# A change to a kernel

A Trainium2 kernel in raw Bass. Each change is traced through the code before it is run; then its result is given, and at the end why.

## The inputs

From the reference program:

~~~python
kernel_name = 'mk_gnn_ffn_d4_gnn_r64_d198d8'
~~~

The reference program's inputs, by name, type and shape:

~~~text
x: float32 [128, 768]
src: int32 [4224]
dst: int32 [4224]
edge_weight: float32 [4224]
L0_gnn_W1: float32 [768, 6144]
L0_gnn_a_src1: float32 [8, 768]
L0_gnn_a_dst1: float32 [8, 768]
L0_gnn_b1: float32 [6144]
L0_gnn_W2: float32 [6144, 768]
L0_gnn_a_src2: float32 [1, 768]
L0_gnn_a_dst2: float32 [1, 768]
L0_gnn_b2: float32 [768]
L0_ffn_v_w: float32 [768]
L0_ffn_v_b: float32 []
L0_ffn_gate_w: float32 [768, 8]
L0_ffn_gate_b: float32 [8]
L0_ffn_w1: float32 [8, 768, 48]
L0_ffn_b1: float32 [8, 48]
L0_ffn_w2: float32 [8, 48, 768]
L0_ffn_b2: float32 [8, 768]
L0_ffn_out_w: float32 [2, 768]
L0_ffn_out_b: float32 [768]
L0_ffn_bk_scale: float32 [768]
L1_gnn_W: float32 [768, 768]
L1_gnn_b: float32 [768]
L1_ffn_Wg: float32 [768, 4]
L1_ffn_bg: float32 [4]
L1_ffn_Wge: float32 [4, 768, 8]
L1_ffn_bge: float32 [4, 8]
L1_ffn_W1: float32 [32, 768, 48]
L1_ffn_b1: float32 [32, 48]
L1_ffn_W2: float32 [32, 48, 768]
L1_ffn_b2: float32 [32, 768]
L2_gnn_Wd: float32 [768, 24]
L2_gnn_bd: float32 [24]
L2_gnn_Wu: float32 [24, 768]
L2_gnn_bu: float32 [768]
L2_gnn_W1: float32 [768, 256]
L2_gnn_b1: float32 [256]
L2_gnn_W2: float32 [256, 768]
L2_gnn_b2: float32 [768]
L2_ffn_w_in: float32 [64, 768]
L2_ffn_g_in: float32 [768]
L2_ffn_w_out: float32 [768, 32]
L2_ffn_g_out: float32 [32]
L3_gnn_W1: float32 [768, 768]
L3_gnn_b1: float32 [768]
L3_gnn_W2: float32 [768, 768]
L3_gnn_b2: float32 [768]
L3_ffn_wq: float32 [768, 768]
L3_ffn_bq: float32 [768]
L3_ffn_wk: float32 [768, 768]
L3_ffn_bk: float32 [768]
L3_ffn_wv: float32 [768, 768]
L3_ffn_bv: float32 [768]
L3_ffn_wo: float32 [768, 768]
L3_ffn_bo: float32 [768]
L3_ffn_ln1_g: float32 [768]
L3_ffn_ln1_b: float32 [768]
L3_ffn_ln2_g: float32 [768]
L3_ffn_ln2_b: float32 [768]
L3_ffn_fc1_w: float32 [48, 768]
L3_ffn_fc1_b: float32 [48]
L3_ffn_fc2_w: float32 [768, 48]
L3_ffn_fc2_b: float32 [768]
L3_ffn_r_ln_g: float32 [768]
L3_ffn_r_ln_b: float32 [768]
L3_ffn_r_in_w: float32 [512, 768]
L3_ffn_r_in_b: float32 [512]
L3_ffn_r_o1_w: float32 [512, 1024]
L3_ffn_r_o1_b: float32 [512]
L3_ffn_r_o2_w: float32 [256, 512]
L3_ffn_r_o2_b: float32 [256]
L3_ffn_r_o3_w: float32 [4, 256]
L3_ffn_r_o3_b: float32 [4]
L3_ffn_lra_down: float32 [3, 256, 768]
L3_ffn_lra_up: float32 [3, 768, 256]
~~~

## The kernel

This version passes the check below. Parts that the changes do not touch are left out, as marked.

~~~python
import concourse.bass as bass
from concourse import mybir
from contextlib import ExitStack
F32 = mybir.dt.float32
BF16 = mybir.dt.bfloat16
I32 = mybir.dt.int32
ALU = mybir.AluOpType
ACT = mybir.ActivationFunctionType
AX = mybir.AxisListType
P = 128
D = 768
C = D // P
UNIT = C * D
# ... lines 14 to 17 left out
WIN = 512
# ... lines 19 to 40 left out
for _k in range(SLOTS):
    SLOT_AT.append(RING)
    RING += UNIT + {2: C * N36, 7: C * MLP}.get(_k, 0)
# ... lines 44 to 57 left out
    ROWS[_name] = (_at, _at + _n)
    _at += _n
NROWS = _at
UNITS = [
    [("l0_w1", 0, P, C * H0), ("l0_w2", C * H0, P, 3 * D)],
    [("l1_w", 0, P, UNIT)],
    [("l1f_w1a", 0, P, C * (N36 + D)), ("gatew1", 0, P, C * (N36 + D))],
    [("l1f_w1b", 0, P, UNIT)],
    [("l1f_w2a", 0, P, UNIT)],
    [("l1f_w2b", 0, P, UNIT)],
    [("l2_w1", 0, P, C * HID2), ("l2_w2", 1536, P, 2 * D), ("l2_win", 3072, P, C * 2 * BIT),
     ("l2_wd", 3456, P, C * DOWN), ("l2_wu", 3600, DOWN + 1, D)],
    [("l3_w1", 0, P, UNIT)],
    [("l3_w2", 0, P, UNIT)],
    [("r_in", 0, P, C * RHD), ("r_o2", 3072, P, 4 * RHD // 2), ("r_o3", 4096, P, 8)],
    [("wq", 0, P, UNIT)],
    [("r_o1", 0, P, 8 * RHD), ("fc1", 8 * RHD, P, C * MLP)],
    [("wk", 0, P, UNIT)],
    [("wv", 0, P, UNIT)],
    [("wo", 0, P, UNIT)],
    [("down", 0, P, C * (MLP + D))],
    [("up", 0, P, UNIT)],
]
FIRST_SLOT = 0
(U_L0, U_L1, U_L1W1A, U_L1W1B, U_L1W2A, U_L1W2B, U_L2, U_L3A, U_L3B, U_RIN, U_Q, U_RO1, U_K, U_V,
 U_O, U_DOWN, U_UP) = range(len(UNITS))
def build(nc, a, out):
    ctx = ExitStack()
    with ctx:
        def sb(name, shape, dt=F32):
            return ctx.enter_context(nc.sbuf_tensor(name, shape, dt))
        def sem(name):
            return ctx.enter_context(nc.semaphore(name))
        ring = sb("ring", [P, RING])
        x = sb("x", [P, D])
        xb = sb("xb", [P, D])
        xn = sb("xn", [P, D])
        xT = sb("xT", [P, C, P])
        g1 = sb("g1", [P, D])
        g2 = sb("g2", [P, D])
        g3 = sb("g3", [P, D])
        g4 = sb("g4", [P, D])
# ... lines 100 to 107 stand in the diff
        count = sb("count", [P, P])
        absent = sb("absent", [P, P])
        adj1T = sb("adj1T", [P, P])
        adj2T = sb("adj2T", [P, P])
        att = sb("att", [P, 2, P])
        attnT = sb("attnT", [P, 2, P])
        alpha = sb("alpha", [P, 2, 2])
        soft = sb("soft", [P, 4])
        stats = sb("stats", [P, 2, 6])
        thirds = sb("thirds", [P, 3, 6])
        mv = sb("mv", [P, 2])
        var = sb("var", [P, 1])
        rstd = sb("rstd", [P, 1])
        mhalf2 = sb("mhalf2", [P, 2])
        mhalf = mhalf2[:, 0:1]
        ones = sb("ones", [P, P])
        gatew = sb("gatew", [P, C * (E0 + 1)])
        lin = sb("lin", [P, 40])
        tk = sb("tk", [P, 5, 32])
        tks = sb("tks", [P, 2, 4])
        desc = sb("desc", [P, E1N])
        comb = sb("comb", [P, 44])
        identb = sb("identb", [P, P], BF16)
        combT = sb("combT", [P, P])
        cells = sb("cells", [P, 128])
        bias1 = sb("bias1", [P, 2])
        zT = sb("zT", [P, P])
        idx = sb("idx", [P, 2, EC], I32)
        idxb = sb("idxb", [P, 2, EC], BF16)
        ew = sb("ew", [P, 2, EC])
        ewb = sb("ewb", [P, 3, EC], BF16)
        ps = ctx.enter_context(nc.psum_tensor("ps", [P, 8 * WIN], F32))
        def bank(n, w=WIN, off=0, rows_=P):
            return ps[0:rows_, n * WIN + off:n * WIN + off + w]
        def head_psum(par):
            return ps[:, 0:D] if par == 0 else ps[:, WIN + 256:WIN + 256 + D]
        def score_ps(at):
            return ps[:, at * P:(at + 1) * P] if at < 10 else ps[:, (at + 2) * P:(at + 3) * P]
        def hat_at(c):
            return bank(4 + c // 2, P, c % 2 * P) if c < 5 else bank(7, P)
        ident = shiftm[:, P:2 * P]
        def slot_part(k, lo=0, hi=UNIT, parts=P):
            return ring[0:parts, SLOT_AT[k] + lo:SLOT_AT[k] + hi]
        scratch = slot_part(4, 0, 4 * UNIT).bitcast(BF16)
# ... lines 152 to 155 left out
        iotai = slot_part(7, UNIT - P, UNIT).bitcast(I32)
# ... lines 157 to 159 left out
        w_out_q = g3[0:BIT, 256:640].bitcast(BF16)
# ... lines 161 to 163 left out
        S = {}
# ... lines 165 to 168 left out
        for name in ("x_in w1_second_in w1_first0_in w1_first1_in w1_first2_in w1_first3_in w1_first4_in cols_in graph_in small_in avec_in w1_in0 w1_in1 w2_in0 w2_in1 w2_used hprod "
                     "h_rows alpha_ready score_sum negmax exped "
# ... lines 171 to 176 left out
        for u, parts in enumerate(UNITS):
            slot = (FIRST_SLOT + u) % SLOTS
            filled[slot] += 16 * len(parts)
# ... lines 180 to 182 left out
        def unit(u, name, rearr=None, **kw):
            slot = landed[u][0]
            for part, c0, parts, n in UNITS[u]:
                if part == name:
                    v = slot_part(slot, c0, c0 + n, parts)
# ... lines 188 to 203 left out
        fold_row = tk[0:2].rearrange("p a b -> p (a b)")[:, 0:MLP]
        fold_rows, mlp = att[:, 0, 0:2 * MLP], att[:, 1, :]
        fc2T = h1[:, 0:C * (MLP + 1)]
        lower, upper = slice(0, MLP + 1), slice(64, 64 + MLP + 1)
        woT, wo_mid = h1[:, 512:512 + C * BIT], h1[0:2 * BIT, D:D + EVEN]
        y_two = g1[:, 2 * P:2 * P + 2 * BIT]
        gate, y = g1[:, BIT:2 * BIT], g1[:, 3 * BIT:4 * BIT]
        mean_rows = h2[:, 0:RHD]
        third_at = (0, 2 * WIN, WIN)
        def node_psum(n):
            return bank(6 + n, EVEN, 128 * n)
        def early_T(c):
            return bank((4, 5, 0)[c // 2], P, c % 2 * P)
        def bits_T(n, w=D // 4, off=0):
            return bank(4 + n, w, off)
        def bit_psum(n, off=0):
            return bank(1, n, off)
        def rank_psum(n):
            return bank((7, 3)[n], EVEN)
        def even(at, n):
            return bank(at + n, EVEN)
        adj_scaled, adj1T_scaled = adj2T, absent[:]
        wuT, up_first = attnT[:].rearrange("p a b -> p (a b)")[:, 0:C * (DOWN + 1)], att[0:DOWN + 1].rearrange("p a b -> p (a b)")
        def col(name, i=None, n=1):
            lo, hi = COLS[name]
            return cols[:, lo:hi] if i is None else cols[:, lo + i:lo + i + n]
        def row(name):
            lo, hi = ROWS[name]
            return rows[:, lo:hi]
        def wait(eng, name, value):
            if value >= 1:
                eng.wait_ge(s(name), value)
        used = {name: 0 for name in ("dve_step", "pool_step", "act_step")}
        def chained(eng, name, ins):
            used[name] += 1
            ins.then_inc(S[name], 1)
            eng.wait_ge(S[name], used[name])
        def first_chunk(c):
            return f"w1_first{c}_in" if c < C - 1 else "w1_in0"
        block = ctx.enter_context(nc.Block())
        def broadcast_row(src, n):
            return src.rearrange("(o n) -> o n", o=1).broadcast_to([P, n])
# ... lines 246 to 252 stand in the diff
                    sp.wait_ge(S["hprod"], h - 1)
                sp.dma_start(slot_part(par), a["gat_w1"][bass.ds(h, 1)].rearrange("o p n -> (o p) n")) \
                    .then_inc(S[f"w1_in{par}"], 16)
            def load_w2(h, par):
                if h >= 2:
                    sp.wait_ge(S["w2_used"], h - 1)
                sp.dma_start(slot_part(2 + par), a["gat_w2"][bass.ds(h, 1)].rearrange("o p n -> (o p) n")) \
                    .then_inc(S[f"w2_in{par}"], 16)
            def load_step(h, par):
                load_w1(h + 1, 1 - par)
                load_avec(h)
                load_w2(h - 1, 1 - par)
            def load_unit(u):
                slot = landed[u][0]
                for name, c0, parts, n in UNITS[u]:
                    to, of = slot_part(slot, c0, c0 + n, parts), a[name]
                    if name in SHARED:
                        lo, hi = SHARED[name]
                        to = to.rearrange("p (c n) -> p c n", c=C)[:, :, lo:hi]
                        of = of.rearrange("p (c n) -> p c n", c=C)
                    sp.dma_start(to, of).then_inc(S[f"slot{slot}_in"], 16)
            sp.dma_start(x[:], a["x"]).then_inc(S["x_in"], 16)
            w1_0 = a["gat_w1"][0:1].rearrange("o p n -> (o p) n")
            for c in range(C):
                sp.dma_start(slot_part(0, c * D, (c + 1) * D), w1_0[:, c * D:(c + 1) * D]).then_inc(S[first_chunk(c)], 16)
            half = UNIT // 2
            w1_1 = a["gat_w1"][1:2].rearrange("o p n -> (o p) n")
# ... lines 280 to 286 stand in the diff
            sp.wait_ge(S["hprod"], 7)
            load_unit(0)
            load_w2(7, 1)
            load_avec(8)
            for u in (U_L1, U_L1W1A, U_L1W1B, U_L2, U_L1W2A, U_L1W2B, *range(U_L3A, len(UNITS))):
                if u == U_L1:
                    sp.wait_ge(S["hprod"], 8)
                if u == U_L1W1A:
                    sp.wait_ge(S["w2_used"], 7)
                if u == U_L1W1B:
                    sp.wait_ge(S["hprod"], 9)
                if u == U_L2:
                    sp.wait_ge(s("edges_summed"), 1)
                if u >= SLOTS:
                    sp.wait_ge(s(released[u - SLOTS][0]), released[u - SLOTS][1])
                if u - SLOTS == U_L2:
                    sp.wait_ge(s("w_quantised"), 1)
                load_unit(u)
            for n, (lo, hi) in enumerate(HALVES):
                sp.wait_ge(s("result_ready"), n + 1)
                sp.dma_start(out[:, lo:hi], xb[:, lo:hi]).then_inc(S["out_done"], 16)
            sp.wait_ge(S["out_done"], 32)
        @block.gpsimd
        def _(pool):
            def link(ins):
                chained(pool, "pool_step", ins)
            def inverse_root(k, root=rstd[:], of=var[:], half=mhalf):
                pool.wait_ge(s("var_ready"), k)
                pool.tensor_tensor(root, of, half, ALU.pow).then_inc(s("rstd_ready"), 1)
            link(pool.memset(mhalf2[:], -0.5))
            pool.memset(shiftm[:], 0.0).then_inc(S["pool_step"], 1)
            used["pool_step"] += 1
            pool.wait_ge(S["pool_step"], used["pool_step"])
            pool.affine_select(out=shiftm[:], in_=shiftm[:], compare_op=ALU.not_equal, fill=1.0, base=P,
                               pattern=[[-1, 3 * P]], channel_multiplier=1).then_inc(s("constants"), 1)
            inverse_root(1)
            pool.wait_ge(s("constants"), 1)
            pool.tensor_copy(identb[:], ident).then_inc(s("constants"), 1)
            link(pool.iota(iotai, [[1, P]], base=0, channel_multiplier=0))
            pool.tensor_copy(iotab, iotai).then_inc(s("constants"), 1)
            pool.memset(ones[:], 1.0).then_inc(s("constants"), 1)
            pool.memset(zT[:], 1.0).then_inc(s("constants"), 1)
            steps8 = tk[:, 0, 0:E1N].bitcast(I32)
# ... lines 330 to 352 left out
            pool.wait_ge(S["x_in"], 16)
            pool.tensor_tensor(xb[:], x[:], row0[:], ALU.add).then_inc(s("xb_ready"), 1)
            pool.wait_ge(S["elu_ready"], 8)
            link(pool.memset(g1[0:11, :], 1.0))
            pool.dma_start(g1[8:11, :], a["bk_scale"].rearrange("(o n) -> o n", o=1).broadcast_to([3, D])) \
# ... lines 358 to 360 left out
            pool.wait_ge(S["alpha_ready"], 9)
            link(pool.memset(g3[:], 0.0))
# ... lines 363 to 373 left out
            pool.tensor_tensor(g3[0:11, :], g2[0:11, :], g1[0:11, :], ALU.mult).then_inc(s("tail_ready"), 1)
            inverse_root(2)
            load_row(avec[:], "l1_b1", 2 * D)
# ... lines 377 to 380 left out
            residual_bias(2, row1[:])
            load_row(row0[:], "g_in")
            pool.dma_start(g4[0:BIT, :], a["l2_wout"]).then_inc(s("in_wout"), 16)
            pool.wait_ge(S["xb_ready"], 2)
            load_row(row1[:], "l2_b2")
# ... lines 386 to 388 left out
            residual_bias(4, row1[:])
            pool.wait_ge(s("hid_ready"), 5)
            load_row(avec[:, 0:D], "l3_b1")
            load_row(avec[:, D:2 * D], "bv")
            pool.wait_ge(S["xb_ready"], 3)
            load_row(row1[:], "l3_b2")
# ... lines 395 to 398 left out
            pool.dma_start(row0[lower, :], a["fc2"]).then_inc(s("in_fc2"), 16)
            pool.dma_start(row0[upper, EVEN:D], a["fc2"][:, EVEN:D]).then_inc(s("in_fc2"), 16)
            inverse_root(8)
            pool.wait_ge(s("in_l3_b2"), 16)
            residual_bias(6, row1[:])
            inverse_root(10, both_root, both_var, mhalf2[:])
            load_row(avec[:, 0:D], "bo")
            inverse_root(11)
        @block.scalar
        def _(act):
            def copy(dst, src):
                return nc.scalar.activation(dst, src, ACT.Copy)
            def link(ins):
                chained(act, "act_step", ins)
# ... lines 413 to 417 left out
            def affine_T(name, dst, vectors, signal):
                for value, chunks in ((1, (0, 1)), (3, (4,))):
                    act.wait_ge(s(name), value)
                    for c in chunks:
                        last = nc.scalar.activation(dst[:, c * P:(c + 1) * P], hat_at(c), ACT.Identity,
                                                    bias=col(vectors + "_b", c), scale=col(vectors + "_g", c))
                    last.then_inc(s(signal + "_outer"), 1)
            def head_rows(h, par):
                wait(act, "hprod", h + 1)
                if h >= 2:
                    wait(act, "agg_ready", h - 1)
                    wait(act, "alpha_ready", h - 1)
                copy(h1[:, par * D:(par + 1) * D], head_psum(par)).then_inc(S["h_rows"], 1)
            def head_exp(h):
                wait(act, "negmax", h + 1)
                nc.scalar.activation(att[:, 0, :], att[:, 1, :], ACT.Exp, bias=soft[:, 1:2]) \
                    .then_inc(S["exped"], 1)
            def head_attnT(h, par):
                wait(act, "attnT_ps", h + 1)
                copy(attnT[:, par, :], bank(7, P, 384)).then_inc(S["attnT_ready"], 1)
            def head_elu(h):
                wait(act, "z_neg", h + 1)
# ... lines 440 to 456 left out
            act.dma_start(row0[:], broadcast_row(a["gat_b2"], D)).then_inc(S["small_in"], 16)
            act.dma_start(row1[:], broadcast_row(a["l1_b"], D)).then_inc(S["small_in"], 16)
# ... lines 459 to 524 left out
            copy(g3[:, 0:HID2], bank(2, HID2)).then_inc(s("l2_copied"), 1)
# ... lines 526 to 558 left out
            for part in (lower, upper):
                copy(row1[part, 0:EVEN], ps[part, 2 * WIN:2 * WIN + EVEN]).then_inc(s("mlp_copied"), 1)
# ... lines 561 to 601 left out
            for k, lo, hi in ((1, EVEN, 512), (2, 512, D)):
                nc.scalar.activation(g4[:, lo:hi], rank_psum(1)[:, lo - EVEN:hi - EVEN], ACT.Copy, scale=sel[:, k:k + 1]) \
# ... lines 604 to 606 left out
        def _(dve):
            def link(ins):
                chained(dve, "dve_step", ins)
# ... lines 610 to 616 left out
                link(nc.vector.bn_aggr(mv[:], stats[:].rearrange("p a b -> p (a b)")))
                nc.vector.tensor_scalar(var[:], mv[:, 1:2], LN_EPS, None, ALU.add).then_inc(s("var_ready"), 1)
                dve.wait_ge(s("rstd_ready"), k)
            def normalise(k, dst, src, signal, copied=None):
                whiten(k)
                for n, (lo, hi) in enumerate(((0, D // 2), (D // 2, D))):
                    if copied is not None:
                        dve.wait_ge(s(("x_part", "residual")[n]), copied)
                    nc.vector.tensor_scalar(dst[:, lo:hi], src[:, lo:hi], mv[:, 0:1], rstd[:], ALU.subtract, ALU.mult) \
                        .then_inc(s(signal), 1)
            def centre(k, copied=None):
                link(nc.vector.bn_aggr(mv[:], stats[:].rearrange("p a b -> p (a b)")))
                nc.vector.tensor_scalar(var[:], mv[:, 1:2], LN_EPS, None, ALU.add).then_inc(s("var_ready"), 1)
                for n, (lo, hi) in enumerate(((0, D // 2), (D // 2, D))):
                    if copied is not None:
                        dve.wait_ge(s(("x_part", "residual")[n]), copied)
                    nc.vector.tensor_scalar(xn[:, lo:hi], x[:, lo:hi], mv[:, 0:1], None, ALU.subtract) \
                        .then_inc(s("xn_ready"), 1)
            def scaled(dst, product, bias):
                return nc.vector.scalar_tensor_tensor(out=dst, in0=product, scalar=rstd[:], in1=bias, op0=ALU.mult,
                                                      op1=ALU.add)
            def affine_T(name, dst, vectors, signal):
                for value, chunks in ((2, (2, 3)), (4, (5,))):
                    dve.wait_ge(s(name), value)
                    for c in chunks:
                        last = nc.vector.tensor_scalar(dst[:, c * P:(c + 1) * P], hat_at(c), col(vectors + "_g", c),
                                                       col(vectors + "_b", c), ALU.mult, ALU.add)
                    last.then_inc(s(signal + "_inner"), 1)
            def part_T(k):
                dve.wait_ge(s("T_ps"), 3 * k - 1)
                nc.vector.tensor_copy(xT[:, 2:4, :], bank(5, 2 * P).rearrange("p (c n) -> p c n", n=P)) \
                    .then_inc(s("T_inner_ready"), 1)
            dve.wait_ge(S["x_in"], 16)
            for n in range(2):
                statistics(n, x)
            normalise(1, xn, x, "xn_ready")
            dve.wait_ge(S["graph_in"], 48)
            link(nc.vector.tensor_copy(idxb[:], idx[:]))
            dve.wait_ge(s("constants"), 3)
            iota_rows = iotab.unsqueeze(1).broadcast_to([P, EC, P])
            part_T(1)
            for n, dst in ((0, oh_dst), (1, oh_src[:, 0])):
                nc.vector.tensor_tensor(dst, iota_rows, idxb[:, n, :].unsqueeze(2).broadcast_to([P, EC, P]),
# ... lines 660 to 671 stand in the diff
                wait(dve, "attn_ready", h)
                if h >= 1:
                    wait(dve, "attnT_ps", h)
                nc.vector.scalar_tensor_tensor(out=att[:, 0, :], in0=bank(7, P, 256), scalar=alpha[:, par, 1:2],
                                               in1=absent[:], op0=ALU.add, op1=ALU.add).then_inc(S["score_sum"], 1)
                wait(dve, "score_sum", h + 1)
                link(nc.vector.scalar_tensor_tensor(out=att[:, 1, :], in0=att[:, 0, :], scalar=LEAK, in1=att[:, 0, :],
                                                    op0=ALU.mult, op1=ALU.max))
                nc.vector.tensor_reduce(soft[:, 1:2], att[:, 1, :], AX.X, ALU.max, negate=True).then_inc(S["negmax"], 1)
                wait(dve, "exped", h + 1)
                link(nc.vector.tensor_tensor_reduce(att[:, 1, :], att[:, 0, :], count[:], 1.0, SEG_EPS, ALU.mult, ALU.add,
                                                    soft[:, 2:3]))
                link(nc.vector.reciprocal(soft[:, 3:4], soft[:, 2:3]))
                nc.vector.tensor_scalar(att[:, 1, :], att[:, 1, :], soft[:, 3:4], None, ALU.mult) \
                    .then_inc(S["attn_ready"], 1)
            def head_z(h):
                wait(dve, "agg_ready", h + 1)
                wait(dve, "elu_ready", h)
                b1 = cols[:, C * h:C * h + C]
                nc.vector.tensor_tensor(g1[:].rearrange("p (c n) -> p c n", n=P),
                                        ps[:, 6 * WIN:6 * WIN + D].rearrange("p (c n) -> p c n", n=P),
                                        b1.unsqueeze(2).broadcast_to([P, C, P]), ALU.add).then_inc(S["z_ready"], 1)
                wait(dve, "z_ready", h + 1)
                nc.vector.tensor_scalar(g2[:], g1[:], 0.0, None, ALU.min).then_inc(S["z_neg"], 1)
            def head_elu(h, par):
                wait(dve, "z_exp", h + 1)
                if h >= 2:
                    wait(dve, "w2_used", h - 1)
                nc.vector.scalar_tensor_tensor(out=h2[:, par * D:(par + 1) * D], in0=g2[:], scalar=-1.0, in1=g1[:],
                                               op0=ALU.add, op1=ALU.max).then_inc(S["elu_ready"], 1)
            def step(h, par, last=False):
                head_softmax(h, par)
                if not last:
                    head_alphas(h + 1, 1 - par)
                head_z(h)
                head_elu(h, par)
            deg, root = cell("degree", 2), cell("deg_root", 2)
            def degrees(n, adjT):
                nc.vector.tensor_reduce(deg[:, n:n + 1], adjT[:], AX.X, ALU.add).then_inc(s("degree"), 1)
            def half_adjacency(n, adjT):
                dve.wait_ge(s("deg_root"), n + 1)
                nc.vector.tensor_scalar(adjT[:], adjT[:], root[:, n:n + 1], None, ALU.mult).then_inc(s("adj_half"), 1)
            def whole_adjacency(n, adjT):
                dve.wait_ge(s("adj_ps"), n + 1)
                nc.vector.tensor_scalar(adjT[:], bank(3, P), root[:, n:n + 1], None, ALU.mult).then_inc(s("adj_ready"), 1)
            dve.wait_ge(s("onehots"), 2)
            head_alphas(0, 0)
            dve.wait_ge(s("counted"), 1)
            link(nc.vector.tensor_copy(count[:], bank(3, P)))
            link(nc.vector.tensor_scalar(absent[:], count[:], 1.0, None, ALU.min))
            link(nc.vector.tensor_scalar(absent[:], absent[:], BIG, -BIG, ALU.mult, ALU.add))
            dve.wait_ge(S["cols_in"], 16)
            head_softmax(0, 0)
            head_alphas(1, 1)
            head_z(0)
            head_softmax(1, 1)
            head_elu(0, 0)
            head_alphas(2, 0)
            head_z(1)
            head_elu(1, 1)
            link(nc.vector.tensor_tensor(adj1T[:], count[:], ident, ALU.add))
            degrees(0, adj1T)
            half_adjacency(0, adj1T)
            def weigh_edges(n):
                for at in range(20 * n, min(20 * n + 20, 3 * EC)):
                    e, k = at // 3, at % 3
                    last_ = nc.vector.tensor_scalar(oh_src[:, 1 + k, e, :], iotab, idxb[:, 1, e:e + 1], ewb[:, k, e:e + 1],
                                                    ALU.is_equal, ALU.mult)
                last_.then_inc(s("ew_rows"), 1)
            step(2, 0)
            dve.wait_ge(s("ew_parts"), 1)
            weigh_edges(0)
            whole_adjacency(0, adj1T)
            for h in range(3, 7):
                step(h, h % 2)
                weigh_edges(h - 2)
            step(7, 1, last=True)
            missing = cell("missing", 14)
            for lv in range(7):
                for d, off in enumerate((P + 2 ** lv, P - 2 ** lv)):
                    last = nc.vector.tensor_reduce(missing[:, 2 * lv + d:2 * lv + d + 1], shiftm[:, off:off + P], AX.X, ALU.add)
            link(last)
            link(nc.vector.tensor_scalar(missing, missing, -1.0, 1.0, ALU.mult, ALU.add))
            level_row = row("l0_gate")[:, E0:E0 + 1]
            dve.wait_ge(S["small_in"], SMALL)
# ... lines 757 to 763 stand in the diff
                                                    ALU.add, share[:, k:k + 1]))
            dve.wait_ge(S["hprod"], 9)
            for k in range(2):
                link(nc.vector.tensor_tensor_reduce(g3[:, WIN:D], bank(5, D - WIN), avec[:, k * D + WIN:(k + 1) * D], 1.0, 0.0,
                                                    ALU.mult, ALU.add, share[:, 2 + k:3 + k]))
            nc.vector.tensor_tensor(alpha[:, 0, :], share[:, 0:2], share[:, 2:4], ALU.add).then_inc(S["alpha_ready"], 1)
            nc.vector.tensor_copy(h1[:, WIN:D], bank(5, D - WIN)).then_inc(S["h_rows"], 1)
            wait(dve, "alpha_ready", 9)
            head_softmax(8, 0)
            def add_residual(k, at, base, worth_each=None):
                for n, (lo, hi) in enumerate(HALVES):
                    dve.wait_ge(s("rows_ps"), 2 * k - 1 + n)
                    part = ps[:, at + lo:at + hi]
                    if worth_each is None:
                        ins = nc.vector.tensor_tensor(x[:, lo:hi], part, base[:, lo:hi], ALU.add)
                    else:
                        ins = nc.vector.scalar_tensor_tensor(out=x[:, lo:hi], in0=part, scalar=worth_each, in1=base[:, lo:hi],
                                                             op0=ALU.mult, op1=ALU.add)
                    if n == 0:
                        link(ins)
                    else:
                        ins.then_inc(s("residual"), 1)
                        dve.wait_ge(s("residual"), k)
                    statistics(n, x)
            def measure(k, at):
                for n, (lo, hi) in enumerate(HALVES):
                    dve.wait_ge(s("rows_ps"), 2 * k - 1 + n)
                    nc.vector.bn_stats(stats[:, n, :], ps[:, at + lo:at + hi]).then_inc(s("measured"), 1)
                dve.wait_ge(s("measured"), 2 * k)
            measure(1, 0)
            centre(2, copied=1)
            part_T(2)
            def grouped(v, groups, n):
                return v.rearrange("p (g n) -> p g n", n=n)
            def wide(v, groups, n):
                return v.unsqueeze(2).broadcast_to([P, groups, n])
            def pick(src, dst, groups, n, shifted=None):
                top, order = tks[:, 1, 0:groups], desc[:, 0:n].unsqueeze(1).broadcast_to([P, groups, n])
                t = grouped(tk[:, 0, 0:groups * n], groups, n)
                link(nc.vector.tensor_reduce(top, src, AX.X, ALU.max))
                if shifted is not None:
                    link(nc.vector.tensor_tensor(shifted, src, wide(top, groups, n), ALU.subtract))
# ... lines 806 to 829 left out
            def green_level(lv, meanwhile=None):
                dve.wait_ge(s("green_state"), lv + 1)
                nc.vector.tensor_tensor(prod.rearrange("p (d m k) -> p d m k", d=2, k=5)[:, :, :, 4], directions,
                                        missing[:, 2 * lv:2 * lv + 2].unsqueeze(2).broadcast_to([P, 2, 16]), ALU.mult) \
# ... lines 834 to 838 left out
                for d in range(2):
                    own = state[:, 16 * d:16 * d + 16].rearrange("p (a k) -> p a k", k=4)
                    far = bank(7, 16, 16 * d).rearrange("p (k b) -> p b k", b=4)
                    nc.vector.tensor_tensor(prod[:, 80 * d:80 * d + 80].rearrange("p (a b k) -> p a b k", a=4, k=5)[:, :, :, 0:4],
                                            own.unsqueeze(2).broadcast_to([P, 4, 4, 4]),
                                            far.unsqueeze(1).broadcast_to([P, 4, 4, 4]), ALU.mult) \
# ... lines 845 to 848 left out
                if lv == 4:
# ... lines 850 to 853 left out
                    last = nc.vector.tensor_tensor(directions, directions, largest.unsqueeze(2).broadcast_to([P, 2, 16]),
# ... lines 855 to 861 left out
            nc.vector.tensor_scalar(directions[:, :, 0:6:5], lin[:, E0:E0 + 1].unsqueeze(2).broadcast_to([P, 2, 2]), 1.0, -5.0,
# ... lines 863 to 899 left out
            for m, (vector, block_, at) in enumerate(((pq[:, 0, :], w_blk, 0), (r_vec, q_blk, 2))):
                nc.vector.tensor_tensor(terms[:, 0:8].rearrange("p (c r) -> p c r", c=2)[:, :, at:at + 2],
                                        vector.unsqueeze(1).broadcast_to([P, 2, 2]), block_, ALU.mult) \
                    .then_inc(S["dve_step"], 1)
            used["dve_step"] += 2
            link(nc.vector.tensor_tensor(terms[:, 8:12].rearrange("p (c r) -> p c r", c=2),
                                         pq[:, 1, :].unsqueeze(1).broadcast_to([P, 2, 2]), w_blk, ALU.mult))
# ... lines 907 to 960 left out
            def hidden_bias(g):
                dve.wait_ge(s("hid_mm"), g + 2)
                scaled(h1[:, g * H0:(g + 1) * H0], bank(g, H0, N36 if g == 0 else 0), avec[:, g * H0:(g + 1) * H0]).then_inc(s("hid_ready"), 1)
# ... lines 964 to 983 left out
            nc.vector.tensor_reduce(wabs[0:BIT, 1:2], g4[0:BIT, :], AX.X, ALU.add, apply_absolute_value=True) \
# ... lines 985 to 993 left out
            link(nc.vector.tensor_scalar(g1[0:BIT, :], g4[0:BIT, :], winv[0:BIT, 1:2], ROUND, ALU.mult, ALU.add))
# ... lines 995 to 1031 left out
            link(nc.vector.scalar_tensor_tensor(out=g1[:], in0=x[:], scalar=mv[:, 0:1], in1=row0[:], op0=ALU.subtract,
                                                op1=ALU.mult))
            link(nc.vector.tensor_reduce(largest, g1[:], AX.X, ALU.max, apply_absolute_value=True))
            def integers(dst, tmp, n, parts):
                cuts = [(k * n // parts, (k + 1) * n // parts) for k in range(parts)]
# ... lines 1037 to 1040 left out
                for k, (lo, hi) in enumerate(cuts):
                    dve.wait_ge(S["dve_step"], used["dve_step"] - parts + k + 1)
# ... lines 1043 to 1072 left out
            nc.vector.tensor_scalar(y_two.rearrange("p (a b) -> p a b", b=BIT), bits_y.unsqueeze(1).broadcast_to([P, 2, BIT]),
# ... lines 1074 to 1096 left out
            def biased_T(dst, ps_at, bias):
                return nc.vector.tensor_tensor(dst.rearrange("p (c n) -> p c n", n=P),
                                               ps[:, ps_at:ps_at + D].rearrange("p (c n) -> p c n", n=P),
                                               bias.unsqueeze(2).broadcast_to([P, C, P]), ALU.add)
# ... lines 1101 to 1107 left out
            biased_T(g3[:], 4 * WIN, col("bk")).then_inc(s("k_ready"), 1)
# ... lines 1109 to 1126 left out
            for g in range(3):
# ... lines 1128 to 1130 left out
                nc.vector.tensor_tensor(v, v, total[:, 4 * g:4 * g + 4].unsqueeze(2).broadcast_to([P, 4, P]), ALU.mult) \
                    .then_inc(s("p_ready"), 1)
            def heads_values(n):
                lo, hi = HALVES[n]
                dve.wait_ge(s("v_ps"), n + 1)
                nc.vector.tensor_tensor(g4[:, lo:hi], ps[:, 6 * WIN + lo:6 * WIN + hi], avec[:, D + lo:D + hi], ALU.add) \
# ... lines 1137 to 1140 left out
            link(nc.vector.scalar_tensor_tensor(out=g3[:], in0=avec[:, 0:D], scalar=bit[:, 0:1], in1=xn[:], op0=ALU.mult,
# ... lines 1142 to 1146 left out
            for n, (lo, hi) in enumerate(HALVES):
                dve.wait_ge(s("wo_ps"), n + 1)
                nc.vector.scalar_tensor_tensor(out=g1[:, lo:hi], in0=ps[:, 4 * WIN + lo:4 * WIN + hi],
                                               scalar=bit[:, 0:1], in1=g3[:, lo:hi], op0=ALU.mult, op1=ALU.add) \
# ... lines 1151 to 1168 left out
            link(nc.vector.tensor_copy(mlp, bit[:, 1:2].broadcast_to([P, P])))
            dve.wait_ge(s("mlp_copied"), 6)
            nc.vector.tensor_scalar(mlp.rearrange("p (a b) -> p a b", b=64)[:, :, 0:MLP],
                                    fold_rows[:, 0:MLP].unsqueeze(1).broadcast_to([P, 2, MLP]), bit[:, 1:2], None, ALU.mult) \
                .then_inc(s("mlp_rows"), 1)
            link(nc.vector.tensor_tensor(xb[:], x[:], g1[:], ALU.add))
            for k, lo, hi in LOWER:
                link(nc.vector.tensor_scalar(g4[:, lo:hi], bank(2, EVEN, MLP)[:, lo:hi], sel[:, k:k + 1], None, ALU.mult))
            dve.wait_ge(s("rank_ps"), 1)
            for k, lo, hi in LOWER:
                nc.vector.scalar_tensor_tensor(out=g4[:, lo:hi], in0=rank_psum(0)[:, lo:hi], scalar=sel[:, k:k + 1],
                                               in1=g4[:, lo:hi], op0=ALU.mult, op1=ALU.add).then_inc(s("rank_lower"), 1)
# ... lines 1181 to 1190 left out
        def _(pe):
# ... lines 1192 to 1203 left out
                    if c in before:
                        pe.wait_ge(s(name), before[c])
                    last = tr(T_at(c), src[:, c * P:(c + 1) * P], ident)
                    if c % 2:
                        last.then_inc(s("T_ps"), 1)
            def aggregate(src, adjT, name, before):
                for c in range(C):
                    if c in before:
                        pe.wait_ge(s(name), before[c])
                    last = mm(T_at(c), src[:, c * P:(c + 1) * P], adjT[:], start=True, stop=True)
                    if c % 2:
                        last.then_inc(s("T_ps"), 1)
            def transpose_hats(src, name, signal):
                for c in range(C):
                    if c % 3 == 0:
                        pe.wait_ge(s(name), 1 + c // 3)
                    last = tr(hat_at(c), src[:, c * P:(c + 1) * P], ident)
                    if c != 0 and c != 2:
                        last.then_inc(s(signal), 1)
            def in_halves(k):
                return {0: 2 * k - 1, 3: 2 * k}
            def wait_T(k, c):
                if c in (0, 4):
                    pe.wait_ge(s("T_outer_ready"), 2 * k - 1 + c // 4)
                if c == 2:
                    pe.wait_ge(s("T_inner_ready"), k)
            def turn_fc2():
                pe.wait_ge(s("in_fc2"), 32)
                pe.wait_ge(s("mlp_copied"), 2)
                for c in range(C):
                    last_ = tr(bank(7, MLP + 1, c * (MLP + 1)), row0[lower, c * P:(c + 1) * P],
                               ident[0:MLP + 1, 0:MLP + 1])
                last_.then_inc(s("mlp_ps"), 1)
            def product(k, u, name, at, signal, between=None):
                wait_unit(pe, u)
                w = unit(u, name, "p (c n) -> p c n", c=C)
                for lo, hi in HALVES:
                    if between is not None and lo > 0:
                        between()
                    for c in range(C):
                        if lo == 0:
                            wait_T(k, c)
# ... lines 1246 to 1253 stand in the diff
                    pe.wait_ge(S["h_rows"], n - 1)
                w = slot_part(par).rearrange("p (c n) -> p c n", c=C)
                at = 0 if par == 0 else WIN + 256
                parts = ((0, WIN), (WIN, D)) if par == 0 else ((256, D), (0, 256))
                for lo, hi in parts:
                    if lo != parts[0][0]:
                        if after_first is not None:
                            after_first()
                        wait(pe, "h_rows", n)
# ... lines 1263 to 1270 stand in the diff
                            turn_attention(0)
                        last = mm(ps[:, at + lo:at + hi], xT[:, c, :], w[:, c, lo:hi], start=(c == 0), stop=(c == C - 1))
                return last
            def score_row(h, par):
                wait(pe, "alpha_ready", h + 1)
                wait(pe, "score_sum", h)
                wait(pe, "z_ready", h)
                tr(bank(7, P, 256), alpha[:, par, 0:1].broadcast_to([P, P]), ident) \
                    .then_inc(s("score_row_ps"), 1)
            def turn_attention(h):
                wait(pe, "attn_ready", h + 1)
                wait(pe, "attnT_ready", h)
                tr(bank(7, P, 384), att[:, 1, :], ident).then_inc(S["attnT_ps"], 1)
            def aggregate_head(h, par):
                wait(pe, "attnT_ready", h + 1)
                wait(pe, "h_rows", h + 1)
                wait(pe, "z_ready", h)
                for c in range(C):
                    last = mm(ps[:, 6 * WIN + c * P:6 * WIN + (c + 1) * P], h1[:, par * D + c * P:par * D + (c + 1) * P],
                              attnT[:, par, :], start=True, stop=True)
                last.then_inc(S["agg_ready"], 1)
            def head_second(n, par, in_value, chunks=range(C)):
                if 0 in chunks:
                    pe.wait_ge(S[f"w2_in{par}"], in_value)
                    wait(pe, "elu_ready", n + 1)
                w = slot_part(2 + par).rearrange("p (c n) -> p c n", c=C)
                for c in chunks:
                    for lo, hi in HALVES:
                        last = mm(ps[:, 4 * WIN + lo:4 * WIN + hi], h2[:, par * D + c * P:par * D + (c + 1) * P],
                                  w[:, c, lo:hi], start=(n == 0 and c == 0), stop=False)
                return last
            def sum_edges(es):
                for e in es:
                    last = mm(bank(3, 3 * P, P), oh_dst[:, e, :], oh_src[:, 1:4, e, :], start=(e == 0), stop=(e == EC - 1))
                return last
            def turn_adjacency(n, adjT):
                pe.wait_ge(s("adj_half"), n + 1)
                tr(bank(3, P), adjT[:], ident).then_inc(s("adj_ps"), 1)
            def step(h, par, w1_value, w2_value):
                score_row(h, par)
                head_product(h + 1, 1 - par, w1_value, lambda: turn_attention(h)).then_inc(S["hprod"], 1)
                aggregate_head(h, par)
                head_second(h - 1, 1 - par, w2_value).then_inc(S["w2_used"], 1)
# ... lines 1314 to 1316 left out
            w = slot_part(0).rearrange("p (c n) -> p c n", c=C)
# ... lines 1318 to 1322 left out
            last.then_inc(S["hprod"], 1)
# ... lines 1324 to 1328 left out
            head_product(1, 1, 16, halfway=count_edges).then_inc(S["hprod"], 1)
            aggregate_head(0, 0)
            head_product(2, 0, 32, lambda: turn_attention(1), lambda: score_row(1, 1)).then_inc(S["hprod"], 1)
# ... lines 1332 to 1346 left out
            wait(pe, "elu_ready", 8)
            w = slot_part(3).rearrange("p (c n) -> p c n", c=C)
            for (lo, hi), signal in zip(HALVES, ("gat2_first", "hprod")):
# ... lines 1350 to 1360 left out
            wait(pe, "attnT_ready", 9)
            wait(pe, "h_rows", 9)
# ... lines 1363 to 1419 left out
            for lo, hi in HALVES:
                mm(ps[:, WIN + lo:WIN + hi], combT[:], g3[:, lo:hi], start=False, stop=True) \
# ... lines 1422 to 1537 left out
            for n, at in enumerate(third_at):
                for c in range(2):
                    last = mm(ps[:, at:at + third], g3[:, c * P:(c + 1) * P], w[:, c, n * third:(n + 1) * third],
# ... lines 1541 to 1547 left out
            for n in range(2):
                mm(node_psum(n), ident, avec[:, n * EVEN:(n + 1) * EVEN], start=True, stop=False)
            pe.wait_ge(s("residual"), 5)
            mm(bank(1, MLP, P), ident[0:2, 0:1].broadcast_to([2, P]), fold_row, start=True, stop=True)
            mm(bank(1, MLP, P + MLP), ident[0:2, 1:2].broadcast_to([2, P]), fold_row, start=True, stop=False)
            mm(bank(1, MLP, P + MLP), bias1[0:MLP, 1:2].broadcast_to([MLP, P]), ident[0:MLP, 0:MLP], start=False,
# ... lines 1554 to 1655 left out
            for t in range(4):
                last = mm(ps[t * BIT:(t + 1) * BIT, 0:RHD], gmean[:, t:t + 1].broadcast_to([P, BIT]), w[:, 4 + t, :],
# ... lines 1658 to 1673 left out
            def scores():
# ... lines 1675 to 1680 left out
                for h in range(AH):
                    r0, c = (h % 2) * AD, h // 2
                    last = mm(score_ps(POSITION[h]), g2[r0:r0 + AD, c * P:(c + 1) * P], g3[r0:r0 + AD, c * P:(c + 1) * P],
# ... lines 1684 to 1708 left out
            def heads_out(c):
                for half in range(2):
                    at = POSITION[2 * c + half]
                    last_ = mm(out_at(c)[half * AD:(half + 1) * AD],
                               g4[:, c * P + half * AD:c * P + (half + 1) * AD], h2[:, at * P:(at + 1) * P],
                               start=True, stop=True, tile_position=(0, half * AD))
# ... lines 1715 to 1752 left out
            for n, part in enumerate((lower, upper)):
                mm(rank_psum(n), zT[part, :], row1[part, 0:EVEN], start=(n == 0), stop=True, tile_position=(64 * n, 0)) \
                    .then_inc(s("rank_ps"), 1)
            for n, part in enumerate((lower, upper)):
                mm(even(0, n), zT[part, :], row0[part, n * EVEN:(n + 1) * EVEN], start=True, stop=True,
                   tile_position=(64 * n, 0)).then_inc(s("mlp_ps"), 1)
            for c in range(C):
# ... lines 1760 to 1762 left out
                last = tr(T_at(c), g4[:, c * P:(c + 1) * P], ident)
# ... lines 1764 to 1769 left out
def lay_out(np, i):
    a = {"x": i["x"], "edge_weight": i["edge_weight"].reshape(P, EC)}
    a["src"], a["dst"] = i["src"].reshape(P, EC), i["dst"].reshape(P, EC)
    a["gat_w1"] = i["L0_gnn_W1"].reshape(C, P, HEADS1, D).transpose(2, 1, 0, 3).reshape(HEADS1, P, UNIT)
    a["gat_w2"] = i["L0_gnn_W2"].reshape(HEADS1, C, P, D).transpose(0, 2, 1, 3).reshape(HEADS1, P, UNIT)
    a["gat_a"] = np.concatenate([np.concatenate([i["L0_gnn_a_src1"], i["L0_gnn_a_src2"]]),
# ... lines 1776 to 1811 left out
    vectors = [i["L0_gnn_b1"]] + [i["L3_ffn_" + n] for n in ("bq", "bk", "ln1_g", "ln1_b", "r_ln_g", "r_ln_b", "ln2_g",
                                                           "ln2_b", "r_in_b", "r_o1_b", "r_o2_b")]
    a["cols"] = np.concatenate(vectors).reshape(NCOLS, P).T
# ... lines 1815 to 1829 left out
~~~

## The check

Each version is built for the chip and then run in the instruction-level simulator with its race detector on. The run must end, and the outputs must be finite and agree with the reference within bounds. A version can fail by a data race, a semaphore race, a deadlock, NaN or inf, wrong values, a read of memory that it has not written, or a refusal by the build. The simulator fills memory that was never written with NaN and refuses most reads of bytes that still belong to an earlier tile.

## Change 1, to the kernel above

~~~diff
--- before.py
+++ after.py
@@ -100,8 +100,8 @@
         h1 = sb("h1", [P, 2 * D])
         h2 = sb("h2", [P, 2 * D])
         avec = sb("avec", [P, 2 * D])
-        row0 = sb("row0", [P, D])
-        row1 = sb("row1", [P, D])
+        row_pair = sb("row_pair", [P, 2 * D])
+        row0, row1 = row_pair[:, 0:D], row_pair[:, D:2 * D]
         rows = sb("rows", [P, NROWS])
         cols = sb("cols", [P, NCOLS])
         shiftm = sb("shiftm", [P, 3 * P])
@@ -246,7 +246,7 @@
         @block.sync
         def _(sp):
             def load_avec(h):
-                wait(sp, "alpha_ready", h)
+                wait(sp, "alpha_ready", h if h > 2 else h - 1)
                 sp.dma_start(avec[:], a["gat_a"][bass.ds(h, 1), :].broadcast_to([P, 2 * D])).then_inc(S["avec_in"], 16)
             def load_w1(h, par):
                 if h >= 2:
@@ -280,7 +280,14 @@
             sp.dma_start(slot_part(1, 0, half), w1_1[:, 0:half]).then_inc(S["w1_second_in"], 16)
             load_avec(0)
             sp.dma_start(slot_part(1, half, UNIT), w1_1[:, half:UNIT]).then_inc(S["w1_in1"], 16)
-            for h in range(1, 7):
+            sp.wait_ge(S["x_in"], 16)
+            sp.dma_start(row_pair[:], a["gat_a"][1:2, :].broadcast_to([P, 2 * D])).then_inc(S["x_in"], 16)
+            w1_2 = a["gat_w1"][2:3].rearrange("o p n -> (o p) n")
+            sp.wait_ge(S["hprod"], 1)
+            sp.dma_start(slot_part(0, 0, half), w1_2[:, 0:half]).then_inc(S["w1_second_in"], 16)
+            sp.dma_start(slot_part(0, half, UNIT), w1_2[:, half:UNIT]).then_inc(S["w1_in0"], 16)
+            load_w2(0, 0)
+            for h in range(2, 7):
                 load_step(h, h % 2)
             load_avec(7)
             load_w2(6, 0)
@@ -660,12 +667,16 @@
                                         ALU.is_equal).then_inc(s("onehots"), 1)
             def head_alphas(h, par):
                 wait(dve, "h_rows", h + 1)
-                dve.wait_ge(S["avec_in"], 16 * h + 16)
+                if h == 1:
+                    dve.wait_ge(S["x_in"], 32)
+                else:
+                    dve.wait_ge(S["avec_in"], 16 * max(h, 1))
                 wait(dve, "alpha_ready", h)
+                vectors = row_pair if h == 1 else avec
                 hp = h1[:, par * D:(par + 1) * D]
-                link(nc.vector.tensor_tensor_reduce(g3[:], hp, avec[:, 0:D], 1.0, 0.0, ALU.mult, ALU.add,
+                link(nc.vector.tensor_tensor_reduce(g3[:], hp, vectors[:, 0:D], 1.0, 0.0, ALU.mult, ALU.add,
                                                     alpha[:, par, 0:1]))
-                nc.vector.tensor_tensor_reduce(g4[:], hp, avec[:, D:2 * D], 1.0, 0.0, ALU.mult, ALU.add,
+                nc.vector.tensor_tensor_reduce(g4[:], hp, vectors[:, D:2 * D], 1.0, 0.0, ALU.mult, ALU.add,
                                                alpha[:, par, 1:2]).then_inc(S["alpha_ready"], 1)
             def head_softmax(h, par):
                 wait(dve, "score_row_ps", h + 1)
@@ -757,7 +768,7 @@
             link(nc.vector.tensor_scalar(level_row, level_row, -2.0, None, ALU.add))
             share = cell("alpha_share", 4)
             dve.wait_ge(s("gat2_rows"), 1)
-            dve.wait_ge(S["avec_in"], 16 * 9)
+            dve.wait_ge(S["avec_in"], 16 * 8)
             dve.wait_ge(S["alpha_ready"], 8)
             for k in range(2):
                 link(nc.vector.tensor_tensor_reduce(g3[:, 0:WIN], h1[:, 0:WIN], avec[:, k * D:k * D + WIN], 1.0, 0.0, ALU.mult,
@@ -1246,8 +1257,8 @@
                         last = mm(ps[:, at + lo:at + hi], xT[:, c, :], w[:, c, lo:hi], start=(c == 0), stop=(c == C - 1))
                     last.then_inc(s(signal), 1)
             def head_product(n, par, in_value, after_first=None, halfway=None):
-                if n == 1:
-                    pe.wait_ge(S["w1_second_in"], 16)
+                if n in (1, 2):
+                    pe.wait_ge(S["w1_second_in"], 16 * n)
                 else:
                     pe.wait_ge(S[f"w1_in{par}"], in_value)
                 if n >= 2:
@@ -1263,8 +1274,8 @@
                     for c in range(C):
                         if c == 3 and lo == parts[0][0] and halfway is not None:
                             halfway()
-                        if n == 1 and c == 3 and lo == parts[0][0]:
-                            pe.wait_ge(S["w1_in1"], in_value)
+                        if n in (1, 2) and c == 3 and lo == parts[0][0]:
+                            pe.wait_ge(S[f"w1_in{par}"], in_value)
                         if n == 1 and c == 4 and lo == parts[0][0]:
                             score_row(0, 0)
                         if n == 1 and c == 3 and lo == parts[1][0]:
~~~

### Trace

1. The diff by hunk:
 - `row0` and `row1` become views of one `[P, 2*D]` tensor `row_pair`.
 - `load_avec` waits for `alpha_ready` of h-1 when h <= 2.
 - SP drops the h=1 trip. It adds a wait on `x_in` 16, a DMA of `gat_a[1]` into `row_pair` counted on `x_in`, a wait on `hprod` 1, two half loads of `w1_2` counted on `w1_second_in` and `w1_in0`, and `load_w2(0, 0)`.
 - `head_alphas` waits `x_in` 32 for h=1, otherwise `avec_in` 16*max(h,1), and picks `vectors`.
 - The head-8 wait on `avec_in` becomes 128.
 - `head_product` uses `w1_second_in` 16*n for n in (1, 2).
 - The c==3 wait becomes `w1_in{par}` for both heads.

2. Space and shapes. `row_pair` takes 2*768*4 = 6144 bytes per partition, the same as the two old tensors. `row0[:]`, `row0[lower, :]` and `row1[part, 0:EVEN]` are slices of a `[P, D]` view with unchanged columns. `row_pair[:, 0:D]` in the reduce is fp32 SBUF at partition 0, like `avec`. This is legal on VectorE.

3. Does the `avec` chain still count correctly?
 - Loads are h = 0, 2, 3, ..., 8, so `avec_in` reaches 16, 32, 48, ..., 128.
 - Head 0 waits 16, head 2 waits 32, head 3 waits 48, head 7 waits 112 and head 8 waits 128. Every value matches.
 - `load_avec(2)` waits `alpha_ready` 1. That increment sits on the second reduce of head 0, and the first is `link`ed, so both reads of the old `avec` are over. Head 1 reads `row_pair`.
 - `load_avec(3)` waits `alpha_ready` 3, after head 2's reads. Each later load also follows a DVE wait on the earlier count. The chain closes.

4. Is `x_in` safe as a shared counter? SP does `sp.wait_ge(S["x_in"], 16)` before issuing the second DMA on it. The x load has therefore completed all 16 increments first. DVE's and Pool's waits at 16 cannot be met by a mixture, and 32 needs both loads. This closes.

5. Do other writers touch `row_pair`? ScalarE issues `act.dma_start(row0[:], broadcast_row(a["gat_b2"], D))` and the `row1` load of `l1_b`, both on `small_in`. The printed SP lines contain no wait relative to these. Nothing printed orders them after `alpha_ready` 2. Lines 440 to 456, just before them, are left out, so a wait there cannot be confirmed or denied. Pool's first printed read of `row0` is in the `xb` add, where the late value is wanted. This stays an open risk of a write-write conflict and is not decided by printed lines.

6. Slot 0 reuse by `w1_2`. SP waits `hprod` 1, which head 0's product signals on its last matmul, so the reads of slot 0 are over. The second half takes `w1_in0` from 16 to 32. Head 0 already waited for 16 through `first_chunk(5)`, which is `w1_in0`. `head_product(2, 0, 32, ...)` waits 32 at c == 3. UNIT/2 = 3*D covers chunks 0 to 2, so chunk 3 is the first needing the second half. The next load on `w1_in0` is guarded by `hprod` 3. This half closes.

7. Now `w1_second_in`. Its two increments are:
 - `sp.dma_start(slot_part(1, 0, half), w1_1[:, 0:half]).then_inc(S["w1_second_in"], 16)`, the first half of head 1, in slot 1;
 - `sp.dma_start(slot_part(0, 0, half), w1_2[:, 0:half]).then_inc(S["w1_second_in"], 16)`, the first half of head 2, in slot 0.

 The consumer is `pe.wait_ge(S["w1_second_in"], 16 * n)`: 16 for head 1, 32 for head 2. What must hold is that the first DMA has finished its 16 before the second is issued.

8. Does SP establish that? Between the two DMAs it waits `x_in` 16 and `hprod` 1. `x_in` 16 concerns the x load alone. `hprod` 1 is incremented after head 0's product, and that product consumes slot 0, whose data is counted on `w1_first*_in` and `w1_in0`. PE's wait for head 1's first half stands in `head_product(1, 1, 16, halfway=count_edges)`, after the printed `last.then_inc(S["hprod"], 1)`. The few lines inside head 0's product are left out, but the first wait on `w1_second_in` in the printed code is in `head_product`. So `hprod` 1 says nothing about slot 1's first half.

9. Does issue order on SP's queue cover it? The Trainium skill's page DMA: Bandwidth & Descriptors states that completion is not FIFO per issuing engine, that a DMA posts separate +1s from up to 16 engines, and that two DMAs in flight on one semaphore can pass a wait before the earlier one has landed. Here a value of 16 can be, for example, 12 engines of `w1_1` and 4 engines of `w1_2`. PE would then read slot 1 with rows missing. The first SP queue position is earlier, but that is not an order of completion.

10. Do other counters in the kernel differ? `out_done` and `in_fc2` are waited for at their full totals, and `slot{n}_in` at the running totals in `landed`, with SP waiting for `released` before each later load into a slot. `w2_in0` for head 2 is issued after `w2_used` 1, itself after PE's wait for 16. `w1_in1` for head 3 is issued after `hprod` 2, after PE's wait for 16. Chunks 0 to 4 of head 0 each have their own semaphore, and chunk 5 counts on `w1_in0` (step 6). Before the change, `w1_second_in` had one increment only. The partial wait at 16 with a second unordered increment is new.

11. Deadlock check. SP waits `hprod` 1, needing head 0, whose loads precede. `load_step(2)` then waits `hprod` 2, needing slot 1's halves, already issued. `alpha_ready` 1 needs `avec` 0, also issued. Head 1's alphas need `x_in` 32, issued before the `hprod` wait. No cycle appears.

12. Weighing. The counts, slots and reuse of `avec` come out right, so wrong values are not certain. The definite fault is the wait for `w1_second_in` at 16, which increments of two unordered DMAs can meet. It is present on every schedule as an ordering gap. The overlap of `row_pair` with ScalarE's loads is possible but hangs on unprinted lines. The forecast is a semaphore race on `w1_second_in`, with a data race on `row_pair` as the second candidate.

Verdict before the run: it fails with a semaphore race (chance of passing: 15 in 100).

### Result

The version failed with a semaphore race.

~~~text
SemaphoreRace: SP (I-65) increments semaphore 101:w1_second_in from 16 to 32 and is not ordered after PE (I-1523)'s wait for it >= 16, which can be met by SP (I-59) (incremented it to 16) and also by this update: on hardware the wait may pass after either.
~~~

## Trying a fix

Steps 7 to 9 found this fault. I-59 is the first-half load of `w1_1`, I-65 that of `w1_2`, and I-1523 head 1's wait for 16. One repair is to order I-65 after the first 16; SP can wait for them, as step 4 shows for `x_in`.

~~~diff
--- before.py
+++ after.py
@@ -285,4 +285,5 @@
             w1_2 = a["gat_w1"][2:3].rearrange("o p n -> (o p) n")
             sp.wait_ge(S["hprod"], 1)
+            sp.wait_ge(S["w1_second_in"], 16)
             sp.dma_start(slot_part(0, 0, half), w1_2[:, 0:half]).then_inc(S["w1_second_in"], 16)
             sp.dma_start(slot_part(0, half, UNIT), w1_2[:, half:UNIT]).then_inc(S["w1_in0"], 16)
~~~

The new wait puts the second increment after the 16 that head 1's wait counts, so only `w1_1` can meet that wait; 32 still needs both loads. It cannot deadlock, since SP issued the awaited DMA earlier. The other shared counters keep their order. The remaining risk is a hidden data race between the `row_pair` load and ScalarE's loads of `row0` and `row1`, whose placement rests on left-out lines. Chance of passing: 77 in 100.

The patched version passed the check.

The run confirms that the added wait removes the race and that no further fault shows in the simulator; the patched version was not run on a chip. The patch cures the fault: `w1_2`'s first half now follows the full landing of `w1_1`'s. The wait also holds back whatever SP issues after it until `w1_1`'s first half has landed. The remaining risk named in the forecast, on `row_pair`, did not show; what orders those loads is not printed.

## Why change 1 failed

For a wait for at least a count, an uncounted increment is safe when it is ordered after the wait, or after the increments that the wait counted. The later half load followed neither. The message states the first part, and the Trainium skill's DMA page agrees: with two DMAs in flight on one semaphore, early engine completions of the later one can fill the count. A chip could thus read slot 1 before its half lands (not run).

Before the change `w1_second_in` had one increment, and head 2's weights came in one load on `w1_in0`.

The trace in hindsight. The forecast was right. Steps 7 to 9 decided it, and they hold. Step 5's doubt, that ScalarE's loads into `row0` and `row1` could collide with the new load, is not borne out in the simulator: the patched version has the same lines, and what orders them is not printed. The same pass supports step 4 on `x_in` and step 11 on deadlock. Steps 6 and 8 leaned on left-out lines for head 0's waits, and step 10 for the `slot{n}_in` totals; the message confirms step 8's conclusion.

To carry over. When a second DMA is put on a semaphore on which some wait counts only the first, check that the second is ordered after the consumer's wait for the first total or after the first load's full completion; a signal from an earlier product, raised before that wait, gives neither by itself.
